# A change to a kernel

A Trainium2 kernel in Tile for eight cores. Each change is traced through the code before it is run; then its result is given, and at the end why.

## The kernel

This version passes the check below. Lines that stand in the diff are not repeated here, as marked.

~~~python
from concourse import bass, mybir
from concourse.masks import make_identity
BF = mybir.dt.bfloat16
F32 = mybir.dt.float32
ACT = mybir.ActivationFunctionType
ALU = mybir.AluOpType
H = 128
W = 128
# ... lines 9 to 23 stand in the diff
    nc = tc.nc
    x = ins["x"]
    out = outs[0]
    with (
        tc.sbuf_pool(name="const", bufs=1) as const,
        tc.sbuf_pool(name="keep", bufs=1) as keep,
        tc.psum_pool(name="psum", bufs=1) as psum,
    ):
        def ps_f(name):
# ... lines 33 to 288 stand in the diff
~~~

## The check

Each version is built for the chip and then run in the instruction-level simulator with its race detector on. The run must end, and the outputs must be finite and agree with the reference within bounds. A version can fail by a data race, a semaphore race, a deadlock, NaN or inf, wrong values, a read of memory that it has not written, or a refusal by the build. The simulator fills memory that was never written with NaN and refuses most reads of bytes that still belong to an earlier tile. Tile gives a tile its slot at its first write; tiles of one tag take their slots in the order in which the code first writes them, while other ready work may be reordered; a deadlock over slots is found when the kernel is built.

## Change 1, to the kernel above

~~~diff
--- before.py
+++ after.py
@@ -9,15 +9,17 @@
 C = 128
 CL = 16
 RQ = 32
-HALO = 3
-RS = RQ + 2 * HALO
-NST = 4
-RT = RS + NST
-ZW = 3 + 132 + 3
+RS = RQ + 6
+ZW = 138
 NBX = 22
+NB = 23
+GB = 4 * NB
+ZPB = 10 * NB + 2
 NCLS = 24
 WIN = 120
+MTS = 153
 RAD = 2
+EPS = 1e-5
 def input_shard_spec():
     return {"x": (None, ("core_a", "core_b", "hbm"), None, None)}
 def kernel(tc, ins, outs):
@@ -33,256 +35,397 @@
             return psum.tile([128, 512], F32, name=name, tag="f", bufs=5)
         def ps_t(name):
             return psum.tile([128, 1024], BF, name=name, tag="t", bufs=3)
-        ident = const.tile([128, 128], BF, name="ident")
-        make_identity(nc, ident[:])
         stage0 = tc.sbuf_pool(name="stage0", bufs=1)
         s0 = stage0.__enter__()
         xin = s0.tile([128, 2, CL, W], BF, name="xin")
-        qs = [nc.sync, nc.scalar]
         for g in range(4):
             for b in range(2):
-                qs[b].dma_start(
+                nc.sync.dma_start(
                     out=xin[:, b, 4 * g:4 * g + 4, :],
                     in_=x[b, 4 * g:4 * g + 4, :, :].rearrange("c h w -> h c w"),
                 )
         wts = const.tile([128, 4, 128], BF, name="wts")
-        for i, n in enumerate(["Wa", "Wb", "Wg", "Wo"]):
-            nc.gpsimd.dma_start(out=wts[:, i, :], in_=ins["L0_conv_" + n][:, :])
         bias = const.tile([128, 3], BF, name="bias")
+        bbc = const.tile([128, 128], BF, name="bbc")
+        boff = const.tile([1, 18], BF, name="boff")
+        w18 = s0.tile([18, C, 9], BF, name="w18")
+        wdn = s0.tile([128, C, 9], BF, name="wdn")
+        for i, n in enumerate(["Wa", "Wg", "Wb"]):
+            nc.scalar.dma_start(out=wts[:, i, :], in_=ins["L0_conv_" + n][:, :])
         for i, n in enumerate(["ba", "bg", "bo"]):
-            nc.gpsimd.dma_start(out=bias[:, i:i + 1], in_=ins["L0_conv_" + n][:].unsqueeze(1))
-        bbc = const.tile([128, 128], BF, name="bbc")
-        nc.gpsimd.dma_start(out=bbc[:], in_=ins["L0_conv_bb"][:].partition_broadcast(128))
-        wl = tc.sbuf_pool(name="wl", bufs=1)
-        wlp = wl.__enter__()
-        w18 = wlp.tile([18, C, 9], BF, name="w18")
-        nc.gpsimd.dma_start(out=w18[:], in_=ins["L1_conv_w_off"][:, :, :, :].rearrange("j c a b -> j c (a b)"))
-        wdn = wlp.tile([128, C, 9], BF, name="wdn")
-        nc.gpsimd.dma_start(out=wdn[:], in_=ins["L1_conv_w_def"][:, :, :, :].rearrange("o c a b -> o c (a b)"))
-        boff = const.tile([1, 18], BF, name="boff")
-        nc.gpsimd.dma_start(out=boff[:], in_=ins["L1_conv_b_off"][:].unsqueeze(0))
-        z = keep.tile([128, RS, ZW], BF, name="z")
-        nc.gpsimd.memset(z[:], 0.0)
-        x1c = keep.tile([128, RQ, W], BF, name="x1c")
-        osb = keep.tile([128, RQ, W], BF, name="osb")
-        mts = [keep.tile([88, 24, 146], BF, name="mt%d" % i) for i in range(3)]
-        for t in mts:
-            nc.gpsimd.memset(t[:], 0.0)
+            nc.scalar.dma_start(out=bias[:, i:i + 1], in_=ins["L0_conv_" + n][:].unsqueeze(1))
+        nc.scalar.dma_start(out=bbc[:], in_=ins["L0_conv_bb"][:].partition_broadcast(128))
+        nc.scalar.dma_start(out=wts[:, 3, :], in_=ins["L0_conv_Wo"][:, :])
+        nc.sync.dma_start(out=w18[:], in_=ins["L1_conv_w_off"][:, :, :, :].rearrange("j c a b -> j c (a b)"))
+        nc.sync.dma_start(out=boff[:], in_=ins["L1_conv_b_off"][:].unsqueeze(0))
+        nc.sync.dma_start(out=wdn[:], in_=ins["L1_conv_w_def"][:, :, :, :].rearrange("o c a b -> o c (a b)"))
+        ident = const.tile([128, 128], BF, name="ident")
+        make_identity(nc, ident[:])
         ones = const.tile([128, 128], F32, name="ones")
         nc.vector.memset(ones[:], 1.0 / 128.0)
+        warm = const.tile([128, 1], BF, name="warm")
+        nc.vector.memset(warm[:], 0.0)
+        nc.scalar.activation(warm[:], warm[:], ACT.Sigmoid)
+        mts = [keep.tile([GB, NCLS * MTS], BF, name="mt%d" % i) for i in range(2)]
+        for t in mts:
+            nc.vector.memset(t[:], 0.0)
         e0 = const.tile([128, 128], BF, name="e0")
         nc.vector.memset(e0[:], 0.0)
         nc.vector.memset(e0[0:1, :], 1.0)
-        brow = const.tile([128, NCLS, 18], BF, name="brow")
-        nc.vector.memset(brow[:], 0.0)
-        nc.vector.tensor_copy(brow[0:1, :, :], boff[:].unsqueeze(1).to_broadcast([1, NCLS, 18]))
+        z = keep.tile([128, 40, ZW], BF, name="z")
+        zp = keep.tile([128, 24, ZPB], BF, name="zp")
+        x1c = keep.tile([128, RQ, W], BF, name="x1c")
+        osb = keep.tile([128, RQ, W], BF, name="osb")
+        x1t = s0.tile([128, 3 + 2 * H + 3, CL], BF, name="x1t")
         dcol = const.tile([128, 5], F32, name="dcol")
         for d in range(5):
             nc.gpsimd.memset(dcol[:, d:d + 1], float(RAD - d))
-        mhalf = const.tile([128, 8], F32, name="mhalf")
-        nc.gpsimd.memset(mhalf[:], -0.5)
-        woff = const.tile([128, 9, 18], BF, name="woff")
-        pt = ps_t("pw")
-        for k in range(9):
-            nc.tensor.transpose(pt[:, k * 18:(k + 1) * 18], w18[:, :, 8 - k], ident[0:18, 0:18])
-        nc.vector.tensor_copy(woff[:].rearrange("c k j -> c (k j)"), pt[:, 0:162])
-        wd = const.tile([128, 9, 128], BF, name="wd")
-        for h in range(2):
-            pt = ps_t("pw")
-            n = 5 if h == 0 else 4
-            for k in range(n):
-                nc.tensor.transpose(pt[:, k * 128:(k + 1) * 128], wdn[:, :, h * 5 + k], ident[:])
-            nc.vector.tensor_copy(wd[:, h * 5:h * 5 + n, :].rearrange("c k o -> c (k o)"), pt[:, 0:n * 128])
-        x1t = s0.tile([128, 2, CL, 3 + H + 3], BF, name="x1t")
-        nc.gpsimd.memset(x1t[:, :, :, 0:3], -1.0e30)
-        nc.gpsimd.memset(x1t[:, :, :, 131:134], -1.0e30)
-        send = s0.tile([128, 8, RT, CL], BF, name="send")
-        recv = s0.tile([128, 8, RT, CL], BF, name="recv")
-        stat2 = keep.tile([128, 8, 2], F32, name="stat2")
+        nc.gpsimd.memset(x1t[:, 0:3, :], 0.0)
+        nc.gpsimd.memset(x1t[:, 259:262, :], 0.0)
+        recv = s0.tile([128, 8, RS * CL], BF, name="recv")
+        NSR = 8
+        ssend = s0.tile([128, 8, NSR, CL], BF, name="ssend")
+        srecv = s0.tile([128, 8, NSR * CL], BF, name="srecv")
+        stat1 = const.tile([128, 8, 2], F32, name="stat1")
+        stat2 = const.tile([128, 8, 2], F32, name="stat2")
+        sc1 = const.tile([128, 2, 8], F32, name="sc1")
+        sc2 = const.tile([128, 2, 8], F32, name="sc2")
         with tc.sbuf_pool(name="l0", bufs=2) as l0:
-            def combine(mv, n, eps):
-                st = l0.tile([128, n, 2], F32, name="st%d" % n)
-                nc.vector.tensor_copy(st[:, :, 0:1], mv[:, :, 0:1])
-                nc.vector.tensor_tensor(st[:, :, 1:2], mv[:, :, 0:1], mv[:, :, 0:1], op=ALU.mult)
-                nc.vector.tensor_tensor(st[:, :, 1:2], st[:, :, 1:2], mv[:, :, 1:2], op=ALU.add)
+            def combine(mv, u0, n, sc, negmean):
+                me, va = mv[:, u0:u0 + n, 0], mv[:, u0:u0 + n, 1]
+                sq = l0.tile([128, 8], F32, name="sq")
+                nc.vector.tensor_tensor(sq[:, 0:n], me, me, op=ALU.mult)
+                nc.vector.tensor_tensor(va, sq[:, 0:n], va, op=ALU.add)
                 ps = ps_f("pst")
-                nc.tensor.matmul(ps[:, 0:2 * n], lhsT=ones[:], rhs=st[:].rearrange("p n s -> p (n s)"), start=True, stop=True)
-                gm = l0.tile([128, n, 2], F32, name="gm%d" % n)
-                nc.vector.tensor_copy(gm[:].rearrange("p n s -> p (n s)"), ps[:, 0:2 * n])
-                sc = l0.tile([128, n, 3], F32, name="sc%d" % n)
-                nc.vector.tensor_tensor(sc[:, :, 2:3], gm[:, :, 0:1], gm[:, :, 0:1], op=ALU.mult)
-                nc.vector.tensor_tensor(sc[:, :, 2:3], gm[:, :, 1:2], sc[:, :, 2:3], op=ALU.subtract)
-                nc.vector.tensor_scalar(sc[:, :, 2:3], sc[:, :, 2:3], 0.0, eps, op0=ALU.max, op1=ALU.add)
-                nc.gpsimd.tensor_tensor(sc[:, :, 0], sc[:, :, 2], mhalf[:, 0:n], op=ALU.pow)
-                nc.vector.scalar_tensor_tensor(sc[:, :, 1:2], gm[:, :, 0:1], -1.0, sc[:, :, 0:1], op0=ALU.mult, op1=ALU.mult)
-                return sc
-            for g in range(4):
-                mv = l0.tile([128, 2, 2], F32, name="mv")
+                nc.tensor.matmul(ps[:, 0:2 * n], lhsT=ones[:], rhs=mv[:, u0:u0 + n, :].rearrange("p n s -> p (n s)"), start=True, stop=True)
+                gm = l0.tile([128, 16], F32, name="gm")
+                nc.vector.tensor_copy(gm[:, 0:2 * n], ps[:, 0:2 * n])
+                gv = gm[:, 0:2 * n].rearrange("p (n s) -> p n s", s=2)
+                nc.vector.scalar_tensor_tensor(sq[:, 0:n], gv[:, :, 0], -1.0, gv[:, :, 0], op0=ALU.mult, op1=ALU.mult)
+                nc.vector.scalar_tensor_tensor(sq[:, 0:n], sq[:, 0:n], EPS, gv[:, :, 1], op0=ALU.add, op1=ALU.add)
+                nc.gpsimd.tensor_scalar(sc[:, 0, u0:u0 + n], sq[:, 0:n], EPS, -0.5, op0=ALU.max, op1=ALU.pow)
+                if negmean:
+                    nc.vector.tensor_scalar(sc[:, 1, u0:u0 + n], gv[:, :, 0], -1.0, None, op0=ALU.mult)
+                else:
+                    nc.vector.scalar_tensor_tensor(
+                        sc[:, 1, u0:u0 + n], gv[:, :, 0], -1.0, sc[:, 0, u0:u0 + n], op0=ALU.mult, op1=ALU.mult)
+            def xu(u):
+                return xin[:, u % 2, 4 * (u // 2):4 * (u // 2) + 4, :]
+            def stats1(u):
+                bs = l0.tile([128, 6], F32, name="bs")
+                nc.vector.bn_stats(bs[:], xu(u).rearrange("p c w -> p (c w)"))
+                nc.vector.bn_aggr(stat1[:, u, :], bs[:])
+            live = {}
+            def stage_a(u):
+                ptr = ps_t("ptr")
+                for j in range(4):
+                    nc.tensor.transpose(ptr[:, j * 128:(j + 1) * 128], xu(u)[:, j, :], ident[:])
+                pT = l0.tile([128, 512], BF, name="pT")
+                nc.vector.tensor_scalar(pT[:], ptr[:, 0:512], sc1[:, 0, u:u + 1], sc1[:, 1, u:u + 1], op0=ALU.mult, op1=ALU.add)
+                live[u] = [pT]
+            def stage_b(u):
+                pT, = live[u]
+                pa = ps_f("pa")
+                nc.tensor.matmul(pa[:], lhsT=wts[:, 0, :], rhs=pT[:], start=True, stop=True)
+                pb = ps_f("pb")
+                for j in range(4):
+                    nc.tensor.matmul(pb[:, j * 128:(j + 1) * 128], lhsT=pT[:, j * 128:(j + 1) * 128], rhs=wts[:, 2, :], start=True, stop=True)
+                pg = ps_f("pg")
+                nc.tensor.matmul(pg[:], lhsT=wts[:, 1, :], rhs=pT[:], start=True, stop=True)
+                aT = l0.tile([128, 512], BF, name="aT")
+                nc.scalar.activation(aT[:], pa[:], ACT.Identity, bias=bias[:, 0:1])
+                bm = l0.tile([128, 4, 128], BF, name="bm")
+                pbv = pb[:].rearrange("p (c l) -> p c l", c=4)
+                if u % 2:
+                    nc.scalar.activation(bm[:], pbv, ACT.Copy)
+                else:
+                    nc.vector.tensor_copy(bm[:], pbv)
+                gT = l0.tile([128, 512], BF, name="gT")
+                nc.scalar.activation(gT[:], pg[:], ACT.Sigmoid, bias=bias[:, 1:2])
+                live[u] = [aT, bm, gT]
+            def stage_c(u):
+                aT, bm, gT = live[u]
+                pab = ps_f("pab")
+                nc.tensor.matmul(pab[:], lhsT=bbc[:], rhs=aT[:], start=True, stop=False)
+                for j in range(4):
+                    nc.tensor.matmul(pab[:, j * 128:(j + 1) * 128], lhsT=bm[:, j, :], rhs=aT[:, j * 128:(j + 1) * 128], start=False, stop=(j == 3))
+                m = l0.tile([128, 512], BF, name="m")
+                nc.vector.tensor_tensor(m[:], pab[:], gT[:], op=ALU.mult)
+                live[u] = [m]
+            def stage_d(u):
+                m, = live.pop(u)
+                b, g = u % 2, u // 2
+                po = ps_f("po")
+                nc.tensor.matmul(po[:], lhsT=wts[:, 3, :], rhs=m[:], start=True, stop=False)
+                for j in range(4):
+                    nc.tensor.matmul(po[:, j * 128:(j + 1) * 128], lhsT=xu(u)[:, j, :], rhs=ident[:], start=False, stop=(j == 3))
+                nc.scalar.activation(
+                    x1t[:, 3 + 128 * b:131 + 128 * b, 4 * g:4 * g + 4].rearrange("p h c -> p c h"),
+                    po[:].rearrange("p (c h) -> p c h", c=4), ACT.Identity, bias=bias[:, 2:3])
+                bs2 = l0.tile([128, 6], F32, name="bs2")
+                nc.vector.bn_stats(bs2[:], po[:])
+                nc.vector.bn_aggr(stat2[:, u, :], bs2[:])
+                nc.vector.tensor_tensor(stat2[:, u, 0:1], stat2[:, u, 0:1], bias[:, 2:3], op=ALU.add)
+            for t in range(11):
+                if t == 0:
+                    stats1(0)
+                    stats1(1)
+                    combine(stat1, 0, 2, sc1, False)
+                if t == 1:
+                    for u in range(2, 8):
+                        stats1(u)
+                    combine(stat1, 2, 6, sc1, False)
+                if t >= 2 and t - 2 < 8:
+                    stage_c(t - 2)
+                if t < 8:
+                    stage_a(t)
+                if t >= 1 and t - 1 < 8:
+                    stage_b(t - 1)
+                if t >= 3:
+                    stage_d(t - 3)
+                if t == 8:
+                    combine(stat2, 0, 6, sc2, True)
+            with tc.collective(replica_groups=[list(range(8))], shared_outs=[recv[:], srecv[:]], sems=2) as cc:
+                xs = x1t[:, 0:38, :]
+                src = bass.AP(tensor=xs.tensor, offset=xs.offset, ap=[list(xs.ap[0]), [32 * CL, 8], [1, RS * CL]])
+                inc0 = cc.remote_dma_broadcast_einops(recv[:], src, remote_sem=cc.sems[0], rearrange="R p S f -> S p R f")
+                combine(stat2, 6, 2, sc2, True)
+                nc.gpsimd.memset(ssend[:], 0.0)
                 for b in range(2):
-                    bs = l0.tile([128, 6], F32, name="bs")
-                    nc.vector.bn_stats(bs[:], xin[:, b, 4 * g:4 * g + 4, :].rearrange("p c w -> p (c w)"))
-                    nc.vector.bn_aggr(mv[:, b, :], bs[:])
-                sc = combine(mv, 2, 1e-5)
-                for b in range(2):
-                    ptr = ps_t("ptr")
-                    for j in range(4):
-                        nc.tensor.transpose(ptr[:, j * 128:(j + 1) * 128], xin[:, b, 4 * g + j, :], ident[:])
-                    pT = l0.tile([128, 512], BF, name="pT")
-                    nc.vector.tensor_scalar(pT[:], ptr[:, 0:512], sc[:, b, 0:1], sc[:, b, 1:2], op0=ALU.mult, op1=ALU.add)
-                    pa = ps_f("pa")
-                    nc.tensor.matmul(pa[:], lhsT=wts[:, 0, :], rhs=pT[:], start=True, stop=True)
-                    pb = ps_f("pb")
-                    for j in range(4):
-                        nc.tensor.matmul(pb[:, j * 128:(j + 1) * 128], lhsT=pT[:, j * 128:(j + 1) * 128], rhs=wts[:, 1, :], start=True, stop=True)
-                    pg = ps_f("pg")
-                    nc.tensor.matmul(pg[:], lhsT=wts[:, 2, :], rhs=pT[:], start=True, stop=True)
-                    aT = l0.tile([128, 512], BF, name="aT")
-                    nc.scalar.activation(aT[:], pa[:], ACT.Identity, bias=bias[:, 0:1])
-                    bm = l0.tile([128, 4, 128], BF, name="bm")
-                    nc.vector.tensor_tensor(bm[:], pb[:].rearrange("p (c l) -> p c l", c=4), bbc[:].unsqueeze(1).to_broadcast([128, 4, 128]), op=ALU.add)
-                    gT = l0.tile([128, 512], BF, name="gT")
-                    nc.scalar.activation(gT[:], pg[:], ACT.Sigmoid, bias=bias[:, 1:2])
-                    pab = ps_f("pab")
-                    for j in range(4):
-                        nc.tensor.matmul(pab[:, j * 128:(j + 1) * 128], lhsT=bm[:, j, :], rhs=aT[:, j * 128:(j + 1) * 128], start=True, stop=True)
-                    m = l0.tile([128, 512], BF, name="m")
-                    nc.vector.tensor_tensor(m[:], pab[:], gT[:], op=ALU.mult)
-                    po = ps_f("po")
-                    nc.tensor.matmul(po[:], lhsT=wts[:, 3, :], rhs=m[:], start=True, stop=False)
-                    for j in range(4):
-                        nc.tensor.matmul(po[:, j * 128:(j + 1) * 128], lhsT=xin[:, b, 4 * g + j, :], rhs=ident[:], start=False, stop=(j == 3))
-                    nc.scalar.activation(
-                        x1t[:, b, 4 * g:4 * g + 4, 3:131], po[:].rearrange("p (c h) -> p c h", c=4), ACT.Identity, bias=bias[:, 2:3]
-                    )
-                    bs2 = l0.tile([128, 6], F32, name="bs2")
-                    xs = l0.tile([128, 512], BF, name="xs")
-                    nc.vector.tensor_copy(xs[:].rearrange("p (c h) -> p c h", c=4), x1t[:, b, 4 * g:4 * g + 4, 3:131])
-                    nc.vector.bn_stats(bs2[:], xs[:])
-                    nc.vector.bn_aggr(stat2[:, b * 4 + g, :], bs2[:])
-                    for q in range(4):
-                        nc.gpsimd.tensor_copy(
-                            send[:, b * 4 + q, 0:RS, 4 * g:4 * g + 4],
-                            x1t[:, b, 4 * g:4 * g + 4, 32 * q:32 * q + RS].rearrange("p c h -> p h c"),
-                        )
-            sc2 = combine(stat2, 8, 1e-5)
-            for s in range(2):
-                full = l0.tile([128, 2, 4, 4], F32, name="full")
-                hi = l0.tile([128, 2, 4, 4], BF, name="hi")
-                lo = l0.tile([128, 2, 4, 4], BF, name="lo")
-                nc.vector.tensor_copy(
-                    full[:].rearrange("p b g j -> p (b g) j"), sc2[:, :, s:s + 1].to_broadcast([128, 8, 4]))
-                nc.vector.tensor_copy(hi[:], full[:])
-                nc.vector.tensor_tensor(lo[:], full[:], hi[:], op=ALU.subtract)
-                for b in range(2):
-                    for r, t in ((RS + 2 * s, hi), (RS + 2 * s + 1, lo)):
-                        nc.vector.tensor_copy(
-                            send[:, b * 4:b * 4 + 4, r, :],
-                            t[:, b, :, :].rearrange("p g j -> p (g j)").unsqueeze(1).to_broadcast([128, 4, 16]),
-                        )
-        with tc.collective(replica_groups=[list(range(8))], shared_outs=[recv[:]], sems=1) as cc:
-            inc = cc.remote_dma_broadcast_einops(
-                recv[:].rearrange("p r h c -> p r (h c)"), send[:].rearrange("p r h c -> p r (h c)"),
-                remote_sem=cc.sems[0], rearrange="R p S f -> S p R f")
-            cc.wait_inc(cc.sems[0], inc, acquire=[recv[:]])
-        rowt = s0.tile([128, RT, C], BF, name="rowt")
-        for h0, h1 in ((RS, RT), (0, 8), (8, 16), (16, 24), (24, 32), (32, RS)):
+                    nc.gpsimd.memset(ssend[:, 4 * b, 4, :], -1.0e30)
+                    nc.gpsimd.memset(ssend[:, 4 * b + 3, 6, :], -1.0e30)
+                for s in range(2):
+                    full = sc2[:, s, :].rearrange("p (g b) -> p b g", b=2)
+                    hi = l0.tile([128, 2, 4], BF, name="hi")
+                    lo = l0.tile([128, 2, 4], BF, name="lo")
+                    nc.vector.tensor_copy(hi[:], full)
+                    nc.vector.tensor_tensor(lo[:], full, hi[:], op=ALU.subtract)
+                    for i, t in enumerate((hi, lo)):
+                        for b in range(2):
+                            tv = t[:, b, :].unsqueeze(1).unsqueeze(3)
+                            for row, q0, q1 in (((i, 0, 4),) if s == 0 else ((2 + i, 0, 4), (4 + i, 1, 4), (6 + i, 0, 3))):
+                                n = q1 - q0
+                                nc.vector.tensor_copy(
+                                    ssend[:, 4 * b + q0:4 * b + q1, row, :].rearrange("p q (g j) -> p q g j", j=4),
+                                    tv.to_broadcast([128, n, 4, 4]))
+                inc1 = cc.remote_dma_broadcast_einops(
+                    srecv[:], ssend[:].rearrange("p r h c -> p r (h c)"), remote_sem=cc.sems[1], rearrange="R p S f -> S p R f")
+                woff0 = l0.tile([128, 9, 18], BF, name="woff0", bufs=1)
+                pt = ps_t("pw")
+                for k in range(9):
+                    nc.tensor.transpose(pt[:, k * 18:(k + 1) * 18], w18[:, :, 8 - k], ident[0:18, 0:18])
+                nc.vector.tensor_copy(woff0[:].rearrange("c k j -> c (k j)"), pt[:, 0:162])
+                wd0 = l0.tile([128, 9, 128], BF, name="wd0", bufs=1)
+                for h in range(2):
+                    pt = ps_t("pw")
+                    n = 5 if h == 0 else 4
+                    for k in range(n):
+                        nc.tensor.transpose(pt[:, k * 128:(k + 1) * 128], wdn[:, :, h * 5 + k], ident[:])
+                    nc.vector.tensor_copy(wd0[:, h * 5:h * 5 + n, :].rearrange("c k o -> c (k o)"), pt[:, 0:n * 128])
+                brow = const.tile([128, NCLS, 18], BF, name="brow")
+                nc.gpsimd.memset(brow[:], 0.0)
+                nc.gpsimd.tensor_copy(brow[0:1, :, :], boff[:].unsqueeze(1).to_broadcast([1, NCLS, 18]))
+                nc.gpsimd.memset(z[:, :, 0:3], 0.0)
+                nc.gpsimd.memset(z[:, :, 131:ZW], 0.0)
+                nc.gpsimd.memset(z[:, RS:40, 3:131], 0.0)
+                nc.gpsimd.memset(zp[:, :, 9 * NB:ZPB], 0.0)
+                cc.wait_inc(cc.sems[0], inc0, acquire=[recv[:]])
+                cc.wait_inc(cc.sems[1], inc1, acquire=[srecv[:]])
+            rowt = s0.tile([128, RS, C], BF, name="rowt")
+            rv = recv[:].rearrange("p s (h c) -> p h s c", c=CL)
+            groups = [(0, 8), (8, 16), (16, 24), (24, 32), (32, RS)]
+            for h0, h1 in groups:
+                nc.vector.tensor_copy(rowt[:, h0:h1, :].rearrange("p h (s c) -> p h s c", s=8), rv[:, h0:h1, :, :])
+            srow = s0.tile([128, NSR, C], BF, name="srow")
             nc.vector.tensor_copy(
-                rowt[:, h0:h1, :].rearrange("p h (s c) -> p h s c", s=8), recv[:, :, h0:h1, :].rearrange("p s h c -> p h s c"))
-        rows = rowt[:]
-        pst = ps_f("pst2")
-        for s in range(2):
-            for t in range(2):
-                nc.tensor.matmul(pst[:, s:s + 1], lhsT=rows[:, RS + 2 * s + t, :], rhs=e0[:, 0:1], start=(t == 0), stop=(t == 1))
-        cst = const.tile([128, 2], F32, name="cst")
-        nc.vector.tensor_copy(cst[:], pst[:, 0:2])
-        for r0 in range(0, RS, 8):
-            n = min(8, RS - r0)
-            ptr = ps_t("pz")
-            for r in range(n):
-                nc.tensor.transpose(ptr[:, r * 128:(r + 1) * 128], rows[:, r0 + r, :], ident[:])
-            pv = ptr[:, 0:n * 128].rearrange("p (r w) -> p r w", r=n)
-            nc.scalar.activation(z[:, r0:r0 + n, 3:131], pv, ACT.Relu, scale=cst[:, 0:1], bias=cst[:, 1:2])
-            a, bnd = max(r0, 3), min(r0 + n, 35)
-            nc.vector.tensor_copy(x1c[:, a - 3:bnd - 3, :], pv[:, a - r0:bnd - r0, :])
-        wl.__exit__(None, None, None)
+                srow[:].rearrange("p h (s c) -> p h s c", s=8), srecv[:].rearrange("p s (h c) -> p h s c", c=CL))
+            pst = ps_f("pst2")
+            for s in range(4):
+                for t in range(2):
+                    nc.tensor.matmul(pst[:, s:s + 1], lhsT=srow[:, 2 * s + t, :], rhs=e0[:, 0:1], start=(t == 0), stop=(t == 1))
+            cst = const.tile([128, 4], F32, name="cst")
+            nc.vector.tensor_copy(cst[:], pst[:, 0:4])
+            woff = const.tile([128, 9, 18], BF, name="woff")
+            nc.vector.tensor_scalar(woff[:], woff0[:], cst[:, 0:1], None, op0=ALU.mult)
+            wd = const.tile([128, 9, 128], BF, name="wd")
+            nc.vector.tensor_scalar(wd[:], wd0[:], cst[:, 0:1], None, op0=ALU.mult)
+            for gi, (r0, r1) in enumerate(groups):
+                n = r1 - r0
+                ptr = ps_t("pz")
+                for r in range(n):
+                    nc.tensor.transpose(ptr[:, r * 128:(r + 1) * 128], rowt[:, r0 + r, :], ident[:])
+                pv = ptr[:, 0:n * 128].rearrange("p (r w) -> p r w", r=n)
+                for a, e, col in ((r0, min(r1, 3), 2), (max(r0, 3), min(r1, 35), 1), (max(r0, 35), r1, 3)):
+                    if a >= e:
+                        continue
+                    dst, src = z[:, a:e, 3:131], pv[:, a - r0:e - r0, :]
+                    if gi % 2:
+                        nc.scalar.activation(dst, src, ACT.Relu, bias=cst[:, col:col + 1])
+                    else:
+                        nc.vector.tensor_scalar(dst, src, cst[:, col:col + 1], 0.0, op0=ALU.add, op1=ALU.max)
+                a, e = max(r0, 3), min(r1, 35)
+                if gi % 2:
+                    nc.vector.tensor_copy(x1c[:, a - 3:e - 3, :], pv[:, a - r0:e - r0, :])
+                else:
+                    nc.scalar.activation(x1c[:, a - 3:e - 3, :], pv[:, a - r0:e - r0, :], ACT.Copy)
         stage0.__exit__(None, None, None)
         with tc.sbuf_pool(name="l1", bufs=2) as l1:
-            msb = [l1.tile([WIN, 216, 88], BF, name="msb%d" % i, bufs=1) for i in range(2)]
-            zw = l1.tile([128, 176, WIN], BF, name="zw", bufs=1)
-            for by in range(8):
-                src0 = z[:, 4 * by:4 * by + 10, 0:12]
-                sap = [list(d) for d in src0.ap]
-                src = bass.AP(tensor=src0.tensor, offset=src0.offset, ap=[sap[0], [6, NBX], [ZW, 10], [1, 12]])
-                nc.vector.tensor_copy(zw[:, by * NBX:(by + 1) * NBX, :].rearrange("p b (s t) -> p b s t", s=10), src)
-            for G in range(2):
+            msb = [l1.tile([WIN, 216, GB], BF, name="msb%d" % i, bufs=1) for i in range(2)]
+            zt = z[:, 0:1, 0:1]
+            def zview(row, ap):
+                return bass.AP(tensor=zt.tensor, offset=zt.offset + row, ap=[list(zt.ap[0])] + ap)
+            def phase_copy(G):
+                for i, yph in enumerate((2, 3, 0, 1)):
+                    if G == 0:
+                        b0, b1 = (0, 5) if yph >= 2 else (1, 5)
+                    else:
+                        b0, b1 = 5, 9
+                    n = b1 - b0
+                    dst = zp[:, yph * 6:yph * 6 + 6, b0 * NB:b1 * NB].rearrange("p x (y j) -> p x y j", j=NB)
+                    src = zview((4 * b0 + yph) * ZW, [[1, 6], [4 * ZW, n], [6, NB]])
+                    if G == 0:
+                        if i % 2:
+                            nc.vector.tensor_copy(dst, src)
+                        else:
+                            nc.scalar.activation(dst, src, ACT.Copy)
+                    else:
+                        nc.gpsimd.tensor_copy(dst, src)
+            hats = [None, None]
+            def offsets(G):
                 po = ps_f("poff")
-                nc.tensor.matmul(po[0:88, 0:432], lhsT=e0[:, 0:88], rhs=brow[:].rearrange("p c j -> p (c j)"), start=True, stop=False)
-                pv = po[0:88, 0:432].rearrange("p (y x j) -> p y x j", y=4, x=6)
+                nc.tensor.matmul(po[0:GB, 0:432], lhsT=e0[:, 0:GB], rhs=brow[:].rearrange("p c j -> p (c j)"), start=True, stop=False)
+                pv = po[0:GB, 0:432].rearrange("p (y x j) -> p y x j", y=4, x=6)
                 for ry in range(-1, 5):
                     for rx in range(-1, 7):
                         y0, y1 = max(ry - 1, 0), min(ry + 1, 3) + 1
                         x0, x1 = max(rx - 1, 0), min(rx + 1, 5) + 1
                         wv = woff[:].rearrange("c (a b) j -> c a b j", a=3)[:, y0 - ry + 1:y1 - ry + 1, x0 - rx + 1:x1 - rx + 1, :]
-                        lhs = zw[:, 88 * G:88 * G + 88, (HALO + ry) * 12 + HALO + rx]
+                        sy, sx = 3 + ry, 3 + rx
+                        st = (4 * G + sy // 4) * NB + sx // 6
+                        lhs = zp[:, (sy % 4) * 6 + sx % 6, st:st + GB]
                         nc.tensor.matmul(pv[:, y0:y1, x0:x1, :], lhsT=lhs, rhs=wv, start=False, stop=(ry == 4 and rx == 6))
-                tt = l1.tile([88, 5, 432], F32, name="tt", tag="S")
+                tt = l1.tile([GB, 5, 432], F32, name="tt", bufs=1)
+                hat = l1.tile([GB, 5, NCLS, 9, 2], BF, name="hat")
+                hv = hat[:].rearrange("p d c k a -> p d (c k a)")
                 for d in range(5):
-                    nc.scalar.activation(tt[:, d, :], po[0:88, 0:432], ACT.Abs, bias=dcol[0:88, d:d + 1])
-                hat = l1.tile([88, 5, 24, 9, 2], BF, name="hat", bufs=1)
-                nc.vector.tensor_scalar(hat[:].rearrange("p d c k a -> p (d c k a)"), tt[:].rearrange("p d n -> p (d n)"), 1.0, -1.0, op0=ALU.min, op1=ALU.add)
+                    nc.scalar.activation(tt[:, d, :], po[0:GB, 0:432], ACT.Abs, bias=dcol[0:GB, d:d + 1])
+                    nc.vector.tensor_scalar(hv[:, d, :], tt[:, d, :], 1.0, -1.0, op0=ALU.min, op1=ALU.add)
+                hats[G] = hat
+            def products(G, k, eng):
+                hat = hats[G]
+                mt = mts[k % 2]
+                hv = hat[:, :, :, k, :].rearrange("p d c a -> p c d a")
+                hy = hv[:, :, :, 0:1].to_broadcast([GB, NCLS, 5, 5])
+                hx = hv[:, :, :, 1].unsqueeze(2).to_broadcast([GB, NCLS, 5, 5])
+                d0 = mt[:, 26:27]
+                o = bass.AP(tensor=d0.tensor, offset=d0.offset, ap=[list(d0.ap[0]), [MTS, NCLS], [12, 5], [1, 5]])
+                eng.tensor_tensor(o, hy, hx, op=ALU.mult)
+            def mt_group(G, k, h, eng):
+                ky, kx = k // 3, k % 3
+                off = (2 - ky) * 12 + 2 - kx
+                mt = mts[k % 2]
+                ptr = ps_t("pm")
+                for i in range(8):
+                    c = 8 * h + i
+                    st = 26 + c * MTS - ((c // 6 + 2) * 12 + c % 6 + 2) + off
+                    nc.tensor.transpose(ptr[0:WIN, i * GB:(i + 1) * GB], mt[:, st:st + WIN], ident[0:GB, 0:GB])
+                c0 = k * NCLS + 8 * h
+                dst, src = msb[G][:, c0:c0 + 8, :].rearrange("p c b -> p (c b)"), ptr[0:WIN, 0:8 * GB]
+                if eng == "a":
+                    nc.scalar.activation(dst, src, ACT.Copy)
+                else:
+                    nc.vector.tensor_copy(dst, src)
+            zws, xws = {}, {}
+            def window(by, eng):
+                zw = l1.tile([128, NBX, WIN], BF, name="zw")
+                eng.tensor_copy(zw[:].rearrange("p b (s t) -> p b s t", s=10),
+                                zview(4 * by * ZW, [[6, NBX], [ZW, 10], [1, 12]]))
+                zws[by] = zw
+                xws[by] = l1.tile([WIN, NBX, 128], BF, name="xw")
+            def xw_group(by, b0, eng):
+                n = min(8, NBX - b0)
+                ptr = ps_t("px")
+                for i in range(n):
+                    nc.tensor.transpose(ptr[0:WIN, i * 128:(i + 1) * 128], zws[by][:, b0 + i, :], ident[:])
+                dst, src = xws[by][:, b0:b0 + n, :].rearrange("p b c -> p (b c)"), ptr[0:WIN, 0:n * 128]
+                if eng == "a":
+                    nc.scalar.activation(dst, src, ACT.Copy)
+                else:
+                    nc.vector.tensor_copy(dst, src)
+            Ss = {}
+            def samp(by, bx, eng):
+                G, byl = by // 4, by % 4
+                if bx == 0:
+                    Ss[by] = l1.tile([128, 36, 132], BF, name="S")
+                sp = ps_f("sp")
+                for i in range(2):
+                    nc.tensor.matmul(sp[:, i * 216:(i + 1) * 216], lhsT=xws[by][:, bx + i, :],
+                                     rhs=msb[G][:, :, byl * NB + bx + i], start=True, stop=True)
+                src = sp[:, 0:432].rearrange("p (i m x) -> p m i x", i=2, x=6)
+                dst = Ss[by][:, :, 6 * bx:6 * bx + 12].rearrange("p m (i x) -> p m i x", i=2)
+                if eng == "a":
+                    nc.scalar.activation(dst, src, ACT.Copy)
+                else:
+                    nc.vector.tensor_copy(dst, src)
+            def wdef(by):
+                pw = ps_f("pwd")
                 for k in range(9):
-                    ky, kx = k // 3, k % 3
-                    mt = mts[k % 3]
-                    for y in range(4):
-                        hv = hat[:, :, 6 * y:6 * y + 6, k, :].rearrange("p d x a -> p x d a")
-                        hy = hv[:, :, :, 0:1].to_broadcast([88, 6, 5, 5])
-                        hx = hv[:, :, :, 1].unsqueeze(2).to_broadcast([88, 6, 5, 5])
-                        p0 = (y + 2) * 12 + 2
-                        dst = mt[:, 6 * y, p0:p0 + 1]
-                        o = bass.AP(tensor=dst.tensor, offset=dst.offset, ap=[list(dst.ap[0]), [147, 6], [12, 5], [1, 5]])
-                        nc.vector.tensor_tensor(o, hy, hx, op=ALU.mult)
-                    off = (2 - ky) * 12 + 2 - kx
+                    nc.tensor.matmul(pw[:], lhsT=wd[:, k, :], rhs=Ss[by][:, 4 * k:4 * k + 4, 0:128], start=(k == 0), stop=(k == 8))
+                nc.vector.tensor_tensor(
+                    osb[:, 4 * by:4 * by + 4, :], pw[:].rearrange("p (y x) -> p y x", y=4), x1c[:, 4 * by:4 * by + 4, :], op=ALU.add)
+            stg = [tc.dram_tile([8, 128, 4 * W], BF, name="stg%d" % i) for i in range(8)]
+            with tc.collective(replica_groups=[list(range(8))], shared_outs=[s[:, :, :] for s in stg], sems=8) as cc:
+                incs = {}
+                def send(by):
+                    incs[by] = cc.remote_dma_broadcast_einops(
+                        stg[by][:, :, :], osb[:, 4 * by:4 * by + 4, :].rearrange("p r w -> p (r w)"),
+                        remote_sem=cc.sems[by], repeat="R p f -> S R p f")
+                def store(by):
+                    cc.wait_inc(cc.sems[by], incs[by], acquire=[stg[by][:, :, :]])
+                    for b in range(2):
+                        [nc.sync, nc.sync][b].dma_start(
+                            out=out[b, :, :, :].rearrange("o (q r) w -> q o r w", q=4)[:, :, 4 * by:4 * by + 4, :].rearrange("q o r w -> q o (r w)"),
+                            in_=stg[by][4 * b:4 * b + 4, :, :])
+                phase_copy(0)
+                window(0, nc.vector)
+                offsets(0)
+                phase_copy(1)
+                window(1, nc.vector)
+                for by in range(2):
+                    for j, b0 in enumerate((0, 8, 16)):
+                        xw_group(by, b0, "a" if j % 2 else "v")
+                offsets(1)
+                for k in range(9):
+                    products(0, k, nc.gpsimd if k % 3 == 2 else nc.vector)
                     for h in range(3):
-                        ptr = ps_t("pm")
-                        for i in range(8):
-                            nc.tensor.transpose(ptr[0:WIN, i * 88:(i + 1) * 88], mt[:, 8 * h + i, off:off + WIN], ident[0:88, 0:88])
-                        c0 = k * 24 + 8 * h
-                        nc.vector.tensor_copy(msb[G][:, c0:c0 + 8, :].rearrange("p c b -> p (c b)"), ptr[0:WIN, 0:704])
-                for byl in range(4):
-                    by = 4 * G + byl
-                    S = l1.tile([128, 36, 132], BF, name="S", tag="S")
-                    xw = l1.tile([WIN, NBX, 128], BF, name="xw")
-                    for b0 in range(0, NBX, 8):
-                        n = min(8, NBX - b0)
-                        ptr = ps_t("px")
-                        for i in range(n):
-                            bx = b0 + i
-                            nc.tensor.transpose(ptr[0:WIN, i * 128:(i + 1) * 128], zw[:, by * NBX + bx, :], ident[:])
-                        nc.scalar.activation(xw[:, b0:b0 + n, :].rearrange("p b c -> p (b c)"), ptr[0:WIN, 0:n * 128], ACT.Copy)
-                    for bx in range(0, NBX, 2):
-                        sp = ps_f("sp")
-                        for i in range(2):
-                            bi = byl * NBX + bx + i
-                            nc.tensor.matmul(sp[:, i * 216:(i + 1) * 216], lhsT=xw[:, bx + i, :], rhs=msb[G][:, :, bi], start=True, stop=True)
-                        for i in range(2):
-                            src = sp[:, i * 216:(i + 1) * 216].rearrange("p (m x) -> p m x", x=6)
-                            dst = S[:, :, 6 * (bx + i):6 * (bx + i) + 6]
-                            if i == 0:
-                                nc.scalar.activation(dst, src, ACT.Copy)
-                            else:
-                                nc.vector.tensor_copy(dst, src)
-                    pw = ps_f("pwd")
-                    for k in range(9):
-                        nc.tensor.matmul(pw[:], lhsT=wd[:, k, :], rhs=S[:, 4 * k:4 * k + 4, 0:128], start=(k == 0), stop=(k == 8))
-                    nc.vector.tensor_tensor(
-                        osb[:, 4 * by:4 * by + 4, :], pw[:].rearrange("p (y x) -> p y x", y=4), x1c[:, 4 * by:4 * by + 4, :], op=ALU.add)
-        with tc.sbuf_pool(name="gat", bufs=1) as gat:
-            every = gat.tile([128, 8, RQ * W], BF, name="every")
-            with tc.collective(replica_groups=[list(range(8))], shared_outs=[every[:]], sems=1) as cc:
-                inc = cc.remote_dma_broadcast_einops(
-                    every[:], osb[:].rearrange("p r w -> p (r w)"), remote_sem=cc.sems[0], repeat="R p f -> S p R f")
-                cc.wait_inc(cc.sems[0], inc, acquire=[every[:]])
-            for b in range(2):
-                qs[b].dma_start(
-                    out=out[b, :, :, :].rearrange("c h w -> c (h w)"),
-                    in_=every[:, 4 * b:4 * b + 4, :].rearrange("p q f -> p (q f)"))
+                        mt_group(0, k, h, "a" if h == 2 else "v")
+                fill = []
+                for by in range(8):
+                    if by < 4:
+                        for k in ([0, 1, 2], [3, 4], [5, 6], [7, 8])[by]:
+                            fill += [lambda k=k: products(1, k, nc.gpsimd)]
+                            fill += [lambda k=k, h=h: mt_group(1, k, h, "v") for h in range(3)]
+                    nfill = len(fill)
+                    fill += []
+                    if by + 2 < 8:
+                        window_at, xg = by + 2, [(by + 2, b0) for b0 in (0, 8, 16)]
+                    else:
+                        xg = []
+                    n = NBX // 2
+                    done = 0
+                    for i in range(n):
+                        samp(by, 2 * i, "a" if by < 4 or i % 2 == 0 else "v")
+                        want = (i + 1) * nfill // n
+                        while done < want:
+                            fill[done]()
+                            done += 1
+                    fill = []
+                    wdef(by)
+                    send(by)
+                    if xg:
+                        window(by + 2, nc.vector)
+                        for j, (a, b0) in enumerate(xg):
+                            xw_group(a, b0, "v")
+                    if by >= 1:
+                        store(by - 1)
+                store(7)
~~~

### Trace

1. The hunks, in order.
   - Constants: `RS=38`, `ZW=138`, `NB=23`, `GB=92`, `ZPB=232`, `MTS=153`.
   - Loads: x on sync; weights move from gpsimd to scalar and sync, and `wts` order becomes Wa, Wg, Wb, Wo.
   - Buffers: two flat `mts` [92, 3672], `z` [128, 40, 138], new `zp` [128, 24, 232], `x1t` now row-major, `ssend`/`srecv` for statistics.
   - Layer 0: stages a to d pipelined over `t`, tags "f" (5 banks) and "t" (3 banks).
   - One collective with two semaphores; the scale is folded into `woff` and `wd`, and masks become a shift of -1.0e30.
   - Layer 1: `phase_copy`, `offsets`, `products`, `mt_group`, `window`, `samp`, `wdef`, then eight sends through DRAM `stg` tiles.

2. Weight loads. Wg is now in slot 1 and Wb in slot 2; `pg` uses `wts[:, 1, :]` and `pb` uses `wts[:, 2, :]`, which agree. The Trainium skill's DMA page says only GpSimd-issued DMAs cast, so would moving them to scalar drop a cast? The dtype of the weights is not printed. x was already loaded by sync and scalar into a BF tile, so x is bf16; no printed line makes the weights differ.

3. Layer 0 pipeline. At t=0: `stats1(0)`, `stats1(1)`, `combine(stat1, 0, 2)`, `stage_a(0)`. At t=1 the other six statistics, then `stage_a(1)`, `stage_b(0)`. At t=2: `stage_c(0)` reads `aT, bm, gT` from t=1, then a(2), b(1). At t=8: c(6), b(7), d(5), then `combine(stat2, 0, 6)`, whose six units are exactly done. At t=10: d(7). Are two buffers enough for `aT`? c(t-2) is issued before b(t-1) and consumes the older slot, so at most two are live. `pT` and `m` follow the same distance of one trip.

4. `pab`: `bbc` with `start=True` over all 512 columns, then four matmuls with `start=False`. The first clears the bank's bits and sets every column's, so the rest accumulate. `(bm + bbc).T @ aT` equals the old sum.

5. First collective. The source AP steps `32 * CL = 512` eight times with 608 elements each: last element 7*512+607 = 4191, and `x1t` has 262*16 = 4192. It stays inside. Windows at batch borders hold the other batch's rows. Are they cleared? Row 4 of `ssend` for q=0 and row 6 for q=3 hold -1.0e30, and the Relu with columns 2 and 3 of `cst` returns 0 there. The scale is positive, so moving it past Relu into `woff` and `wd`, both with channel on the partition, keeps the value.

6. `z`: columns 0:3 and 131:138 and rows 38:40 are memset, and the five groups fill 3:131 of rows 0 to 37. `window(7)` reads rows 28 to 37, columns to 21*6+11 = 137. All written.

7. `mts`: for c=0, `st = off`; for c=23 and off=26, `st = 26+3519-67+26 = 3504`, end 3624 of 3672. Taps end at 26+3519+52 = 3597. For c=0 phase, off=26 the window ends at 26+153c+119, before the next class's 26+153(c+1). At the other end, st is at least 153(c-1)+112, beyond the previous class's last tap 153(c-1)+78. No foreign taps enter.

8. Space in layer 1: `msb` 79488, `tt` 8640, `hat` 8640, `zw` 10560, `xw` 11264, `S` 19008, total 137600. `keep`: 14688+11040+11136+8192+8192 = 53248. With about 6 KB of const that is near 197000 bytes; the SBUF page gives about 208 KiB = 212992. It fits by more than 15 KB.

9. `zp`, the new operand. Writers before `offsets(0)`: `nc.gpsimd.memset(zp[:, :, 9 * NB:ZPB], 0.0)` covers positions 207 to 231. `phase_copy(0)` uses `b0, b1 = (0, 5) if yph >= 2 else (1, 5)` and writes `b0 * NB:b1 * NB`: 0 to 114 for phases 2 and 3, 23 to 114 for phases 0 and 1. Position 115 is the first of `phase_copy(1)` (`b0, b1 = 5, 9`, 115 to 206).

10. Readers in `offsets(0)`: `st = (4 * G + sy // 4) * NB + sx // 6`, slice `st:st + GB`.
    - ry=-1, rx=-1: sy=2, sx=2, st=0, positions 0 to 91. Written.
    - ry=0, rx=3: sy=3, sx=6, st=1, positions 1 to 92, phase 3. Written, since blocks 0 to 4 reach 114.
    - ry=1, rx=-1: sy=4, sx=2, st=23, positions 23 to 114, phase 0. Written exactly to the end.
    - ry=1, rx=3: sy=4, sx=6, st=23+1=24, positions 24 to 115. Position 115 has no writer yet.
    - ry=4, rx=6: sy=7, sx=9, st=24, again 115.

11. Could some line order the later fill first? The code runs `phase_copy(0)`, `window(0, ...)`, `offsets(0)`, then `phase_copy(1)`. Dependencies follow program order, so the gpsimd copy to 115 is a write after the read and waits for it. Was the byte written otherwise? `zp` is a `keep` tile with its own tag and `bufs=1`, and no whole-tile memset exists. The byte was never written.

12. Is it harmless as padding? Position 115 is stationary column 91, which is block 3, j=22, and `NBX = 22` never samples j=22. But column 91 is a real output of `pv`, read through `po[0:GB, 0:432]` into `tt`, `hat` and `mts`, then by `mt_group` transposes over all 92 partitions. So the value is read and carried on. For G=1 the like spill reaches (5)*23+1+91 = 207, which the memset does cover; only G=0 lacks a writer.

13. Remaining places. `hat` has two slots for `hats[0]` and `hats[1]`. `window(by + 2)` comes after `samp(by)` has used slot `by % 2`. The `fill` lists cover k=0..8 before by=4 uses `msb[1]`. Each `stg` has its own semaphore and `store` waits on it.

14. Weighing: the read of `zp` position 115 in phases 0 to 3 by `offsets(0)` occurs on every schedule, before any output. It is a read of memory never written. The unseen weight dtype is a weaker doubt. The forecast is that the version fails by the uninitialised read.

Verdict before the run: it reads memory that it has not written, or goes out of bounds (chance of passing: 5 in 100).

### Result

The version was refused by the build.

~~~text
AssertionError: tensor_scalar on nc.gpsimd: op0=max and op1=pow must each be one of bypass, add, subtract, mult, max, min, is_equal, is_gt, is_ge, is_le, is_lt, the Pool engine's TENSOR_SCALAR op set (neuron-cc: NCC_IXCG966 "Instruction engine check failed (Pool)"; a bit-vector op pair is a Vector-engine-only form there, NCC_IBIR766). not_equal and the bit-vector ops run on nc.vector.tensor_scalar; divide, pow, mod and abs_max on neither engine's tensor_scalar
~~~

## Trying a fix

The message refuses a `tensor_scalar` on `nc.gpsimd` whose `op0=max` and `op1=pow` must both be in Pool's printed op set; `max` is there, `pow` is not. Only `combine` has such a line: `nc.gpsimd.tensor_scalar(sc[:, 0, u0:u0 + n], sq[:, 0:n], EPS, -0.5, ...)`. The change fused the old floor with the old power, which was `nc.gpsimd.tensor_tensor` against `mhalf`, and dropped that tile. Moving the call to `nc.vector` would not serve, since the message bars `pow` from both engines' `tensor_scalar`. The repair needs the floor as a Vector `tensor_scalar` and the power as the accepted Pool `tensor_tensor`, with exponents for up to eight units. The build stopped before the fault of step 10: position 115 of `zp` still needs a writer before `offsets(0)`, so one memset supplies it.

~~~diff
--- before.py
+++ after.py
@@ -91,4 +91,6 @@
         sc1 = const.tile([128, 2, 8], F32, name="sc1")
         sc2 = const.tile([128, 2, 8], F32, name="sc2")
+        mhalf = const.tile([128, 8], F32, name="mhalf")
+        nc.gpsimd.memset(mhalf[:], -0.5)
         with tc.sbuf_pool(name="l0", bufs=2) as l0:
             def combine(mv, u0, n, sc, negmean):
@@ -104,5 +106,6 @@
                 nc.vector.scalar_tensor_tensor(sq[:, 0:n], gv[:, :, 0], -1.0, gv[:, :, 0], op0=ALU.mult, op1=ALU.mult)
                 nc.vector.scalar_tensor_tensor(sq[:, 0:n], sq[:, 0:n], EPS, gv[:, :, 1], op0=ALU.add, op1=ALU.add)
-                nc.gpsimd.tensor_scalar(sc[:, 0, u0:u0 + n], sq[:, 0:n], EPS, -0.5, op0=ALU.max, op1=ALU.pow)
+                nc.vector.tensor_scalar(sq[:, 0:n], sq[:, 0:n], EPS, None, op0=ALU.max)
+                nc.gpsimd.tensor_tensor(sc[:, 0, u0:u0 + n], sq[:, 0:n], mhalf[:, 0:n], op=ALU.pow)
                 if negmean:
                     nc.vector.tensor_scalar(sc[:, 1, u0:u0 + n], gv[:, :, 0], -1.0, None, op0=ALU.mult)
@@ -230,4 +233,5 @@
                 nc.gpsimd.memset(z[:, RS:40, 3:131], 0.0)
                 nc.gpsimd.memset(zp[:, :, 9 * NB:ZPB], 0.0)
+                nc.gpsimd.memset(zp[:, :, 5 * NB:5 * NB + 1], 0.0)
                 cc.wait_inc(cc.sems[0], inc0, acquire=[recv[:]])
                 cc.wait_inc(cc.sems[1], inc1, acquire=[srecv[:]])
~~~

Both halves of the power now use forms that the kernel already has, and `mhalf` adds only 32 bytes per partition. The memset at `5 * NB` gives stationary column 91 a finite value; `phase_copy(1)` overwrites it after `offsets(0)` has read it, and `samp` never takes j=22. The remaining risk is another fault hidden behind the build refusal, in the two collectives or the overlapping source windows of `x1t`. It is moderate, because those lines have not yet run. Chance of passing: 70 in 100.

The patched version passed the check.

The run confirms that the split form builds and that the version passes in the simulator; it was not run on a chip. The patch cures the fault for the check. It gives up the single fused Pool instruction for a Vector and a Pool one. The memset at `5 * NB` was not tested alone, so its need is not proven by a run; letting `phase_copy(0)` copy one more block would also write position 115.

## Why change 1 failed

The rule that decides the case comes from the message: the op set belongs to the engine and to the instruction together, and a Pool `tensor_scalar` has to find both of its ops in it. Before the change the lines were protected by their form: a Vector `tensor_scalar` did the clamp and a Pool `tensor_tensor` took the power, with its exponents read from a tile.

On a chip. The build refuses this version, so no program exists and nothing reaches a chip.

The trace in hindsight. Step 3 is incomplete: it followed `combine` only as calls in the pipeline and never opened its body, and step 1 does not mention the rewritten operation. The removed `mhalf` lines show in the diff that a `tensor_tensor` form had been replaced. The op list is not printed before the run, so the code could raise the question but not settle it alone.

The finding of steps 10 to 12 recounts correctly: for `ry=1, rx=3`, `st=24` and 24+91 = 115, which `phase_copy(0)` leaves unwritten. That read could be met only once the program was built, so the refusal comes first. Step 14's forecast, and the verdict after it, therefore named the wrong failure. The patched version gives position 115 a writer before the read. No run printed here shows that read failing.

Step 8's total of 137600 for layer 1 agrees with its parts, and step 7's bounds hold.

To carry over. When a change puts an operation into another instruction or onto another engine, alone or fused with a second one, check each op against that engine's set for that instruction: on `nc.gpsimd`, `pow` passes as a `tensor_tensor` and is refused as a `tensor_scalar`.
